# A change to a kernel

A Trainium2 kernel in raw Bass. Each change is traced through the code before it is run; then its result is given, and at the end why.

## The inputs

From the reference program:

~~~python
kernel_name = 'mk_gnn_ffn_d1_gnn_r8_44c12b'
~~~

The reference program's inputs, by name, type and shape:

~~~text
x: float32 [6250, 256]
src: int32 [106250]
dst: int32 [106250]
edge_type_400: int32 [106250]
L0_gnn_rel1: float32 [400, 256]
L0_gnn_W_in1: float32 [256, 256]
L0_gnn_W_out1: float32 [256, 256]
L0_gnn_W_loop1: float32 [256, 256]
L0_gnn_b1: float32 [256]
L0_gnn_rel2: float32 [400, 256]
L0_gnn_W_in2: float32 [256, 256]
L0_gnn_W_out2: float32 [256, 256]
L0_gnn_W_loop2: float32 [256, 256]
L0_gnn_b2: float32 [256]
L0_gnn_res: float32 [1]
L0_gnn_mu_w: float32 [256, 256]
L0_gnn_mu_b: float32 [256]
L0_ffn_Wr: float32 [256, 8]
L0_ffn_br: float32 [8]
L0_ffn_W1: float32 [8, 256, 512]
L0_ffn_b1: float32 [8, 512]
L0_ffn_W2: float32 [8, 512, 256]
L0_ffn_b2: float32 [8, 256]
L0_ffn_gamma: float32 [256]
L0_ffn_beta: float32 [256]
~~~

## The kernel

This version passes the check below. Parts that the changes do not touch are left out, as marked.

~~~python
from contextlib import ExitStack
import concourse.bass as bass
from concourse import mybir
ALU = mybir.AluOpType
ACT = mybir.ActivationFunctionType
F32 = mybir.dt.float32
I32 = mybir.dt.int32
U32 = mybir.dt.uint32
F32R = mybir.dt.float32r
AX_X = mybir.AxisListType.X
ds = bass.ds
P = 128
NODES, DIM = 6250, 256
DC = DIM // P
CHUNK = 2 * P
CHUNKS = -(-NODES // CHUNK)
NODES_PAD = CHUNKS * CHUNK
EDGES = 106250
HALF = EDGES // 2
GROUP = 4
RING = 16
GROUPS_IN_RING = RING // GROUP
TILES_HALF = -(-HALF // (P * RING)) * RING
TILES = 2 * TILES_HALF
GROUPS = TILES // GROUP
STEPS = TILES // RING
WIN = 64
HOT_ACT = 2
WINDOWS = -(-NODES // WIN)
ACC_W = NODES_PAD
assert NODES - 1 + WIN <= ACC_W
FAR = 16384
RELS = 400
FULL = RELS // P
REST = RELS - FULL * P
RCHUNKS = FULL + 1
assert 0 < REST and 2 * REST <= P
HID = 512
HC = HID // P
EXPERTS = 8
TOP = 2
EPS = 1e-5
BUFS = 4
CAPACITY = float(-(-NODES * 5 // (4 * EXPERTS)))
def wait_past(eng, sem, value):
    if not isinstance(value, int) or value > 0:
        eng.wait_ge(sem, value)
def wait_apart(eng, sem, value, passed):
    if not isinstance(value, int) or value > 0:
        eng.wait_ge(sem, value)
        eng.sem_inc(passed, 1)
def over_chunks(eng, *stages, ring=2):
    def turn(c, step, q):
        for lag, stage in stages:
            if not isinstance(c, int) or 0 <= c - lag < CHUNKS:
                stage(c - lag, (q - lag) % ring, step + (q - lag) // ring)
    last = max(lag for lag, _ in stages)
    assert last <= ring
    apart = 2 if last else 1
    for c in range(apart * ring):
        turn(c, c // ring, c % ring)
    with eng.Fori(apart, CHUNKS // ring) as i:
        for q in range(ring):
            turn(ring * i + q, i, q)
    for c in range(CHUNKS // ring * ring, CHUNKS + last):
        turn(c, c // ring, c % ring)
class Scope:
    def __init__(self, nc, ctx, name):
        self.nc, self.ctx, self.name = nc, ctx, name
    def sb(self, name, shape, dt=F32):
        return self.ctx.enter_context(self.nc.sbuf_tensor(f"{self.name}_{name}", shape, dt))
    def ps(self, name, shape, dt=F32):
        return self.ctx.enter_context(self.nc.psum_tensor(f"{self.name}_{name}", shape, dt))
    def sem(self, name):
        return self.ctx.enter_context(self.nc.semaphore(f"{self.name}_{name}"))
def rows_of(dram, c):
    return dram[ds(c * CHUNK, CHUNK), :].rearrange("(j p) d -> p j d", p=P)
def transposed(K, c, k):
    return K["acc"][:].rearrange("p n k -> p (n k)")[:, ds((c * DC + k) * CHUNK, CHUNK)]
def phase_setup(nc, K, x, dst_tiles, res, emb, emb_t):
    with ExitStack() as ctx:
        s = Scope(nc, ctx, "set")
        dst_i = s.sb("dst_i", [P, TILES], I32)
        neg = s.sb("neg", [P, TILES])
        real = s.sb("real", [P, TILES])
# ... lines 86 to 97 left out
        mv = s.sb("mv", [P, BUFS, 2, 2])
        rstd = s.sb("rstd", [P, BUFS, 2])
        tr = [s.ps(f"tr{b}", [P, DC, CHUNK]) for b in range(BUFS)]
# ... lines 101 to 106 left out
        x_in = [s.sem(f"x_in{b}") for b in range(BUFS)]
        stats_done = s.sem("stats_done")
        mv_done = s.sem("mv_done")
        rstd_half = s.sem("rstd_half")
        rstd_done = s.sem("rstd_done")
        emb_done = s.sem("emb_done")
        tr_done = s.sem("tr_done")
# ... lines 114 to 118 left out
        def _(sp):
            sp.dma_start(dst_i[:], dst_tiles).then_inc(dst_in, 16)
            sp.dma_start(K["res"][:], res.partition_broadcast(P)).then_inc(res_in, 16)
            def load(c, b, n):
                wait_past(sp, emb_done, c + 1 - BUFS)
                sp.dma_start(x_rows[:, b], rows_of(x, c)).then_inc(x_in[b], 16)
            def store(c, b, n):
                sp.wait_ge(emb_done, c + 1)
                sp.dma_start(rows_of(emb, c), e_rows[:, b]).then_inc(stored[b], 16)
                sp.wait_ge(copied, c + 1)
                sp.dma_start(emb_t[ds(c, 1)].rearrange("o p f -> p (o f)"),
                             e_t[:, b].rearrange("p k n -> p (k n)")).then_inc(stored[b], 16)
            over_chunks(sp, (0, load), (3, store), ring=BUFS)
            sp.wait_ge(res_in, 16)
            for b in range(BUFS):
                sp.wait_ge(stored[b], 32 * -(-(CHUNKS - b) // BUFS))
        @block.gpsimd
        def _(pool):
            pool.memset(K["ident"][:], 0.0).then_inc(consts, 1)
            pool.memset(K["ones_r"][:].bitcast(F32), 1.0).then_inc(consts, 1)
            pool.iota(K["type_of"][:], [[P, RCHUNKS]], base=0, channel_multiplier=1,
                      allow_small_or_imprecise_dtypes=True).then_inc(consts, 1)
            pool.memset(K["minus_half"][:], -0.5).then_inc(consts, 1)
            pool.memset(K["eps"][:], EPS).then_inc(consts, 1)
            pool.memset(K["zeros"][:], 0.0).then_inc(consts, 1)
            pool.iota(K["node_iota"][:], [[1, WIN]], base=0, channel_multiplier=0,
                      allow_small_or_imprecise_dtypes=True).then_inc(consts, 1)
            pool.iota(half_at[:], [[ACC_W, 2], [0, GROUPS // 2]], base=0, channel_multiplier=0,
                      allow_small_or_imprecise_dtypes=True).then_inc(consts, 1)
            pool.wait_ge(consts, 8)
            pool.affine_select(out=K["ident"][:], in_=K["ident"][:], compare_op=ALU.not_equal, fill=1.0,
                               base=0, pattern=[[-1, P]], channel_multiplier=1).then_inc(consts, 1)
            pool.wait_ge(chain, 5)
            pool.partition_all_reduce(group_max[:].rearrange("p h g -> p (h g)"),
                                      row_max[:].rearrange("p h g -> p (h g)"), P,
                                      bass.bass_isa.ReduceOp.max).then_inc(reduced, 1)
            def inverse_deviation(c, b, n):
                pool.wait_ge(mv_done, 2 * c + 2)
                wait_past(pool, emb_done, c + 1 - BUFS)
                pool.tensor_tensor(rstd[:, b], mv[:, b, :, 1], K["eps"][:], ALU.add).then_inc(rstd_half, 1)
                pool.wait_ge(rstd_half, c + 1)
                pool.tensor_tensor(rstd[:, b], rstd[:, b], K["minus_half"][:, 0:2], ALU.pow).then_inc(rstd_done, 1)
            over_chunks(pool, (0, inverse_deviation), ring=BUFS)
        @block.vector
        def _(dve):
# ... lines 164 to 173 left out
            def moments(c, b, n):
                dve.wait_ge(x_in[b], 16 * (n + 1))
                for j in range(2):
                    dve.bn_stats(stats[:, b, j], x_rows[:, b, j]).then_inc(stats_done, 1)
                wait_past(dve, emb_done, c + 1 - BUFS)
                for j in range(2):
                    wait_apart(dve, stats_done, 2 * c + 1 + j, passed)
                    dve.bn_aggr(mv[:, b, j], stats[:, b, j]).then_inc(mv_done, 1)
            def normalize(c, b, n):
                dve.wait_ge(rstd_done, c + 1)
                wait_past(dve, stored[b], 32 * n)
                wait_past(dve, tr_done, c + 1 - BUFS)
                for j in range(2):
                    ins = dve.tensor_scalar(e_rows[:, b, j], x_rows[:, b, j], mv[:, b, j, 0:1],
                                            rstd[:, b, j:j + 1], ALU.subtract, ALU.mult)
                ins.then_inc(emb_done, 1)
# ... lines 190 to 209 left out
        def _(pe):
            pe.wait_ge(consts, 9)
            def transpose(c, b, n):
                pe.wait_ge(emb_done, c + 1)
                wait_past(pe, copied, c + 1 - BUFS)
                for k in range(DC):
                    for j in range(2):
                        ins = pe.transpose(tr[b][:, k, j * P:(j + 1) * P],
                                           e_rows[:, b, j, k * P:(k + 1) * P], K["ident"][:])
                ins.then_inc(tr_done, 1)
            over_chunks(pe, (0, transpose), ring=BUFS)
        @block.scalar
        def _(act):
            def copy(c, b, n):
                act.wait_ge(tr_done, c + 1)
                wait_past(act, stored[b], 32 * n)
                act.copy(e_t[:, b], tr[b][:]).then_inc(copied, 1)
            def clear(c, b, n):
                for h in range(2):
                    act.copy(K["acc"][:, ds(h * ACC_W + c * CHUNK, CHUNK), :], K["zeros"][:]).then_inc(zeroed, 1)
                act.copy(K["deg"][:, ds(c * CHUNK, CHUNK)], K["zeros"][:, :, 0]).then_inc(zeroed, 1)
            act.wait_ge(consts, 8)
            over_chunks(act, (0, copy), (0, clear), ring=BUFS)
def over_groups(eng, *stages):
    def turn(i, q):
        for lag, stage in stages:
# ... lines 236 to 248 left out
    first = layer == 0
# ... lines 250 to 295 left out
        def _(sp):
            def load(g, q, i):
                if q % 2 == 0:
                    for k in (q, q + 1):
                        wait_past(sp, gathered[k], 16 * GROUP * i)
                    sp.dma_start(src_i[:, q // 2], src_idx[ds(2 * i + q // 2, 1)].rearrange("o p k -> p (o k)"))\
                      .then_inc(src_in[q // 2], 16)
                wait_past(sp, hot_done, g - 1)
                wait_past(sp, hot_act, g - 1)
                sp.dma_start(typ[:, q % 2], types[ds(g * GROUP * P, GROUP * P)].partition_broadcast(P))\
                  .then_inc(typ_in[q % 2], 16)
            over_groups(sp, (0, load))
        @block.gpsimd
        def _(pool):
            def gather(g, q, i):
                if isinstance(g, int) and g == GROUPS_IN_RING - 1:
                    pool.wait_ge(rel_split, 3)
                wait_apart(pool, lo_done, g + 1 - GROUPS_IN_RING, passed)
                if q % 2 == 0:
                    wait_apart(pool, src_in[q // 2], 16 * (i + 1), passed)
                for t in range(GROUP * q, GROUP * (q + 1)):
                    at = src_i[:, t // (RING // 2), t % (RING // 2):t % (RING // 2) + 1]
                    pool.indirect_dma_start(xg[:, t, :], None, nodes,
                                            bass.IndirectOffsetOnAxis(ap=at, axis=0)).then_inc(gathered[q], 16)
            over_groups(pool, (0, gather))
        @block.scalar
        def _(act):
            act.dma_start(rel_sb[:, 0:FULL, :], rel[0:FULL * P, :].rearrange("(c p) d -> p c d", p=P))\
               .then_inc(rel_in, 16)
            act.wait_ge(rel_zero, 1)
            for at in (0, 32):
                act.dma_start(rel_sb[at:at + REST, FULL, :], rel[FULL * P:RELS, :]).then_inc(rel_in, 16)
            def high(g, q, i):
                act.wait_ge(messages, g + 1)
                wait_past(act, summed, g - 1)
                act.copy(m_hi[:, q % 2, :, 0:DIM], xg[:, GROUP * q:GROUP * (q + 1), :]).then_inc(hi_done, 1)
            def one_hot(g, q, i):
                act.wait_ge(typ_in[q % 2], 16 * ((2 * i + q // 2) + 1))
                wait_past(act, rel_done, g - 1)
                for c in range(HOT_ACT):
                    act.activation(hot[:, q % 2, c], typ[:, q % 2], ACT.Abs,
                                   bias=K["minus_type"][:, c:c + 1]).then_inc(distances, 1)
                for c in range(HOT_ACT):
                    act.wait_ge(distances, HOT_ACT * g + c + 1)
                    ins = act.activation(hot[:, q % 2, c], hot[:, q % 2, c].bitcast(F32), ACT.Relu,
                                         bias=1.0, scale=-1.0)
                ins.then_inc(hot_act, 1)
            def copy_sums(g, q, i):
                act.wait_ge(summed, g + 1)
                wait_past(act, turned, g - 1)
                act.copy(sums_sb[:, q % 2], sums[q % 2][0:WIN, :]).then_inc(sums_copied, 1)
            widest = act.value_load(K["span"][0:1, 0:1], min_val=0, max_val=2 * FAR)
            with act.If(widest < WIN):
                over_groups(act, (4, copy_sums), (0, one_hot), (2, high))
            with act.Else():
                over_groups(act, (0, one_hot), (2, high))
# ... lines 352 to 377 left out
            def low(g, q, i):
                dve.wait_ge(hi_done, g + 1)
                wait_past(dve, summed, g - 1)
                dve.tensor_tensor(m_lo[:, q % 2], xg[:, GROUP * q:GROUP * (q + 1), :],
                                  m_hi[:, q % 2, :, 0:DIM].bitcast(F32),
                                  ALU.subtract).then_inc(lo_done, 1)
# ... lines 384 to 499 left out
def phase_dense(nc, K, layer, prev_t, next_t, next_rows, W_in, W_out, W_loop, b, tail=None):
    first = layer == 0
    with ExitStack() as ctx:
# ... lines 503 to 510 left out
        tr = [s.ps(f"tr{k}", [P, 2, DIM]) for k in range(2)]
        rows = s.sb("rows", [P, 2, 2, DIM])
        w_in = s.sem("w_in")
        prev_in = [s.sem(f"prev_in{k}") for k in range(2)]
        clamped = s.sem("clamped")
        normed = s.sem("normed")
        scaled_done = s.sem("scaled_done")
        cleared = s.sem("cleared")
        lin_done = s.sem("lin_done")
        tanh_done = s.sem("tanh_done")
        h_done = s.sem("h_done")
        tr_done = s.sem("tr_done")
        rows_done = s.sem("rows_done")
        rows_out = [s.sem(f"rows_out{k}") for k in range(2)]
        t_out = [s.sem(f"t_out{k}") for k in range(2)]
        if not first:
            x, mu_w, mu_b, x2_dram, xl_dram = tail
            mu_sb = s.sb("mu_w", [P, DC, DIM])
            mub_sb = s.sb("mu_b", [P, DIM])
# ... lines 530 to 532 left out
            mv = s.sb("mv", [P, 2, 2, 2])
            rstd = s.sb("rstd", [P, 2, 2])
# ... lines 535 to 538 left out
            x2_done = s.sem("x2_done")
            stats_done = s.sem("stats_done")
            mv_done = s.sem("mv_done")
            rstd_half = s.sem("rstd_half")
            rstd_done = s.sem("rstd_done")
            cols_done = s.sem("cols_done")
            x2_out = [s.sem(f"x2_out{k}") for k in range(2)]
        n_w = 3 + 1 + (0 if first else 2)
        passed = s.sem("passed")
        block = ctx.enter_context(nc.Block())
        @block.sync
        def _(sp):
            for k, w in enumerate((W_in, W_out, W_loop)):
                sp.dma_start(w_sb[:, k], w.rearrange("(c p) m -> p c m", p=P)).then_inc(w_in, 16)
            sp.dma_start(b_sb[:], b.rearrange("(c p) -> p c", p=P),
                         allow_slow_non_contiguous=True).then_inc(w_in, 16)
            if not first:
                sp.dma_start(mu_sb[:], mu_w.rearrange("(c p) m -> p c m", p=P)).then_inc(w_in, 16)
                sp.dma_start(mub_sb[:], mu_b.partition_broadcast(P)).then_inc(w_in, 16)
            def load(c, b, n):
                wait_past(sp, h_done, c - 1)
                sp.dma_start(prev[:, b].rearrange("p k n -> p (k n)"),
                             prev_t[ds(c, 1)].rearrange("o p f -> p (o f)")).then_inc(prev_in[b], 16)
                if not first:
                    wait_past(sp, x2_done, c - 1)
                    sp.dma_start(xb[:, b], rows_of(x, c)).then_inc(x_in[b], 16)
            def store_t(c, b, n):
                sp.wait_ge(h_done, c + 1)
                sp.dma_start(next_t[ds(c, 1)].rearrange("o p f -> p (o f)"),
                             h_t[:, b].rearrange("p k n -> p (k n)")).then_inc(t_out[b], 16)
            def store_rows(c, b, n):
                sp.wait_ge(rows_done, c + 1)
                sp.dma_start(rows_of(next_rows, c), rows[:, b]).then_inc(rows_out[b], 16)
            def store_x2(c, b, n):
                sp.wait_ge(x2_done, c + 1)
                sp.dma_start(rows_of(x2_dram, c), x2[:, b]).then_inc(x2_out[b], 16)
                sp.wait_ge(rows_done, c + 1)
                sp.dma_start(rows_of(xl_dram, c), rows[:, b]).then_inc(rows_out[b], 16)
            if first:
                over_chunks(sp, (0, load), (1, store_t), (2, store_rows))
            else:
                over_chunks(sp, (0, load), (2, store_x2))
            for k in range(2):
                times = (CHUNKS + 1 - k) // 2
                sp.wait_ge(rows_out[k], 16 * times)
                sp.wait_ge(t_out[k] if first else x2_out[k], 16 * times)
        @block.gpsimd
        def _(pool):
            if first:
                def clear(c, b, n):
                    pool.wait_ge(scaled_done, 2 * c + 2)
                    for h in range(2):
                        pool.tensor_copy(K["acc"][:, ds(h * ACC_W + c * CHUNK, CHUNK), :], K["zeros"][:]).then_inc(cleared, 1)
                over_chunks(pool, (0, clear))
                return
            pool.wait_ge(w_in, 16 * n_w)
            def add_bias(c, b, n):
                pool.wait_ge(x_in[b], 16 * (n + 1))
                pool.tensor_tensor(xb[:, b], xb[:, b], mub_sb[:].unsqueeze(1).to_broadcast([P, 2, DIM]),
                                   ALU.add).then_inc(xb_done, 1)
            def inverse_deviation(c, b, n):
                pool.wait_ge(mv_done, 2 * c + 2)
                wait_past(pool, rows_done, c - 1)
                pool.tensor_tensor(rstd[:, b], mv[:, b, :, 1], K["eps"][:], ALU.add).then_inc(rstd_half, 1)
                pool.wait_ge(rstd_half, c + 1)
                pool.tensor_tensor(rstd[:, b], rstd[:, b], K["minus_half"][:, 0:2], ALU.pow).then_inc(rstd_done, 1)
            over_chunks(pool, (0, add_bias), (2, inverse_deviation))
        @block.vector
        def _(dve):
            def scale(c, b, n):
                norm = K["deg"][:, ds(c * CHUNK, CHUNK)]
                if first:
                    dve.tensor_scalar(norm, norm, 1.0, None, ALU.max).then_inc(clamped, 1)
                    wait_apart(dve, clamped, c + 1, passed)
                    dve.reciprocal(norm, norm).then_inc(normed, 1)
                    dve.wait_ge(normed, c + 1)
# ... lines 615 to 629 left out
            def second_norm(c, b, n):
                dve.wait_ge(mu_done, c + 1)
                dve.wait_ge(xb_done, c + 1)
                wait_past(dve, x2_out[b], 16 * n)
                dve.tensor_tensor(x2[:, b], xb[:, b], mu[b][:], ALU.add).then_inc(x2_done, 1)
                dve.wait_ge(x2_done, c + 1)
                for j in range(2):
                    dve.bn_stats(stats[:, b, j], x2[:, b, j]).then_inc(stats_done, 1)
                for j in range(2):
                    wait_apart(dve, stats_done, 2 * c + 1 + j, passed)
                    dve.bn_aggr(mv[:, b, j], stats[:, b, j]).then_inc(mv_done, 1)
                dve.wait_ge(rstd_done, c + 1)
                wait_past(dve, tr_done, c - 1)
                wait_past(dve, rows_out[b], 16 * n)
                for j in range(2):
# ... lines 645 to 653 left out
        def _(pe):
# ... lines 655 to 683 left out
                ins.then_inc(mu_done, 1)
            def to_columns(c, b, n):
                pe.wait_ge(rows_done, c + 1)
                wait_past(pe, cols_done, 2 * c - 2)
                for k in range(DC):
                    for j in range(2):
                        ins = pe.transpose(tr[b][:, k, j * P:(j + 1) * P], rows[:, b, j, k * P:(k + 1) * P],
                                           K["ident"][:])
                ins.then_inc(tr_done, 1)
# ... lines 693 to 697 left out
        def _(act):
            act.wait_ge(w_in, 16 * n_w)
            def tanh(c, b, n):
                act.wait_ge(lin_done, c + 1)
                wait_past(act, h_done, c - 1)
                for m in range(DC):
                    act.activation(th[:, b, m], lin[b][:, m, :], ACT.Tanh, bias=b_sb[:, m:m + 1]).then_inc(tanh_done, 1)
            def copy_rows(c, b, n):
                act.wait_ge(tr_done, c + 1)
                wait_past(act, rows_out[b], 16 * n)
                act.copy(rows[:, b], tr[b][:]).then_inc(rows_done, 1)
            def copy_columns(c, b, n):
                act.wait_ge(tr_done, c + 1)
                whole = not isinstance(c, int) or (c + 1) * CHUNK <= NODES
                real = CHUNK if whole else NODES - c * CHUNK
                for k in range(DC):
                    act.activation(transposed(K, c, k)[:, 0:real], tr[b][:, k, 0:real], ACT.Copy,
                                   accum_out=K["node_sums"][:, k, ds(c, 1)]).then_inc(cols_done, 1)
                    if not whole:
                        act.copy(transposed(K, c, k)[:, real:], tr[b][:, k, real:]).then_inc(cols_done, 1)
            if first:
                over_chunks(act, (0, tanh), (1, copy_rows))
            else:
                over_chunks(act, (0, tanh), (2, copy_columns))
def phase_ffn(nc, K, x2_dram, xl_dram, Wr, br, W1, b1, W2, b2, gamma, beta, out):
    with ExitStack() as ctx:
        s = Scope(nc, ctx, "ffn")
        area = K["acc"][:].rearrange("p n k -> p (n k)")
        used = NODES_PAD * DC
        def carve(*shape):
            nonlocal used
            size = 1
            for n in shape:
                size *= n
            part = area[:, used:used + size]
            used += size
            if len(shape) == 2:
                return part.rearrange("p (a b) -> p a b", a=shape[0])
            return part.rearrange("p (a b c) -> p a b c", a=shape[0], b=shape[1])
        U = TOP * HC
        w1 = carve(TOP, DC, HID)
        w2 = carve(TOP, HC, DIM)
        hid = carve(2, U, CHUNK)
        b2_sb = carve(TOP, DIM)
        affine = carve(3, DIM)
        xl = s.sb("xl", [P, 2, 2, DIM])
        x2 = s.sb("x2", [P, 2, 2, DIM])
        y = s.sb("y", [P, 2, 2, DIM])
        o = s.sb("o", [P, 2, 2, DIM])
        mean_b = carve(DC, P)
        b1_sb = s.sb("b1", [P, TOP, HC])
        wr_sb = s.sb("wr", [P, DC, EXPERTS])
        br_sb = s.sb("br", [P, EXPERTS])
# ... lines 751 to 757 left out
        top_i = s.sb("top_i", [P, 8], U32)
        w_top = s.sb("w_top", [P, TOP])
        stats = s.sb("stats", [P, 2, 2, 6])
        mv = s.sb("mv", [P, 2, 2, 2])
        rstd = s.sb("rstd", [P, 2, 2])
        up = [s.ps(f"up{k}", [P, 512]) for k in range(4)]
        down = [s.ps(f"down{k}", [P, 2, DIM]) for k in range(2)]
# ... lines 765 to 769 left out
        shifted = s.sem("shifted")
        exp_done = s.sem("exp_done")
        top_ready = s.sem("top_ready")
        experts_in = s.sem("experts_in")
        weighted = s.sem("weighted")
        rows_in = [s.sem(f"rows_in{k}") for k in range(2)]
        biased = s.sem("biased")
        up_done = s.sem("up_done")
        gelu_done = s.sem("gelu_done")
        down_done = s.sem("down_done")
        y_done = s.sem("y_done")
        stats_done = s.sem("stats_done")
        mv_done = s.sem("mv_done")
        rstd_half = s.sem("rstd_half")
        rstd_done = s.sem("rstd_done")
        z_done = s.sem("z_done")
        g_done = s.sem("g_done")
# ... lines 787 to 791 left out
        def _(sp):
            sp.dma_start(wr_sb[:], Wr.rearrange("(c p) e -> p c e", p=P)).then_inc(small_in, 16)
            sp.dma_start(br_sb[:], br.partition_broadcast(P)).then_inc(small_in, 16)
            sp.dma_start(affine[:, 0], gamma.partition_broadcast(P)).then_inc(small_in, 16)
            sp.dma_start(affine[:, 1], beta.partition_broadcast(P)).then_inc(small_in, 16)
            sp.wait_ge(top_ready, 1)
            for k in range(TOP):
                e = sp.value_load(top_i[0:1, k:k + 1], min_val=0, max_val=EXPERTS - 1)
                sp.dma_start(w1[:, k], W1[ds(e, 1)].rearrange("o (c p) f -> p (o c) f", p=P)).then_inc(experts_in, 16)
                sp.dma_start(w2[:, k], W2[ds(e, 1)].rearrange("o (c p) d -> p (o c) d", p=P)).then_inc(experts_in, 16)
                sp.dma_start(b1_sb[:, k], b1[ds(e, 1)].rearrange("o (c p) -> p (o c)", p=P),
                             allow_slow_non_contiguous=True).then_inc(experts_in, 16)
                sp.dma_start(b2_sb[:, k], b2[ds(e, 1)].rearrange("o d -> (o d)").partition_broadcast(P)).then_inc(experts_in, 16)
            def load(c, b, n):
                wait_past(sp, o_done, c - 1)
                sp.dma_start(xl[:, b], rows_of(xl_dram, c)).then_inc(rows_in[b], 16)
                sp.dma_start(x2[:, b], rows_of(x2_dram, c)).then_inc(rows_in[b], 16)
            def store(c, b, n):
                sp.wait_ge(o_done, c + 1)
                sp.dma_start(rows_of(out, c), o[:, b]).then_inc(stored[b], 16)
            over_chunks(sp, (0, load), (2, store))
            for k in range(2):
                sp.wait_ge(stored[k], 16 * ((CHUNKS + 1 - k) // 2))
        @block.gpsimd
        def _(pool):
            pool.wait_ge(small_in, 64)
            pool.wait_ge(weighted, 4)
            def add_bias(c, b, n):
                pool.wait_ge(rows_in[b], 32 * (n + 1))
                pool.tensor_tensor(xl[:, b], xl[:, b], affine[:, 2].unsqueeze(1).to_broadcast([P, 2, DIM]),
                                   ALU.add).then_inc(biased, 1)
                pool.tensor_tensor(x2[:, b], x2[:, b], affine[:, 1].unsqueeze(1).to_broadcast([P, 2, DIM]),
                                   ALU.add).then_inc(biased, 1)
            def inverse_deviation(c, b, n):
                pool.wait_ge(mv_done, 2 * c + 2)
                wait_past(pool, z_done, 2 * c - 2)
                pool.tensor_tensor(rstd[:, b], mv[:, b, :, 1], K["eps"][:], ALU.add).then_inc(rstd_half, 1)
                pool.wait_ge(rstd_half, c + 1)
                pool.tensor_tensor(rstd[:, b], rstd[:, b], K["minus_half"][:, 0:2], ALU.pow).then_inc(rstd_done, 1)
            over_chunks(pool, (0, add_bias), (0, inverse_deviation))
        @block.vector
        def _(dve):
            links = 0
            def link(ins):
                nonlocal links
                links += 1
                ins.then_inc(routed, 1)
                dve.wait_ge(routed, links)
# ... lines 840 to 858 left out
            link(dve.max(top[:], rw[:]))
            dve.max_index(top_i[:], top[:], rw[:]).then_inc(top_ready, 1)
            dve.tensor_tensor(lg[:, 0:1], top[:, 1:2], top[:, 0:1], ALU.subtract).then_inc(shifted, 1)
            dve.wait_ge(exp_done, 3)
            link(dve.tensor_scalar(one[:, 3:4], ex[:, 0:1], 1.0, None, ALU.add))
            link(dve.reciprocal(w_top[:, 0:1], one[:, 3:4]))
            link(dve.tensor_tensor(w_top[:, 1:2], ex[:, 0:1], w_top[:, 0:1], ALU.mult))
            dve.wait_ge(experts_in, 128)
            for k in range(TOP):
                dve.tensor_scalar(w2[:, k], w2[:, k], w_top[:, k:k + 1], None, ALU.mult).then_inc(weighted, 1)
            dve.tensor_scalar(affine[:, 2], b2_sb[:, 0], w_top[:, 0:1], None, ALU.mult).then_inc(weighted, 1)
            dve.wait_ge(weighted, 3)
            dve.scalar_tensor_tensor(affine[:, 2], b2_sb[:, 1], w_top[:, 1:2], affine[:, 2], ALU.mult,
                                     ALU.add).then_inc(weighted, 1)
            def moments(c, b, n):
                dve.wait_ge(down_done, c + 1)
                dve.wait_ge(biased, 2 * c + 2)
                dve.tensor_tensor(y[:, b], down[b][:], xl[:, b], ALU.add).then_inc(y_done, 1)
                dve.wait_ge(y_done, c + 1)
                for j in range(2):
                    dve.bn_stats(stats[:, b, j], y[:, b, j]).then_inc(stats_done, 1)
                for j in range(2):
                    wait_apart(dve, stats_done, 2 * c + 1 + j, passed)
                    dve.bn_aggr(mv[:, b, j], stats[:, b, j]).then_inc(mv_done, 1)
            def finish(c, b, n):
                dve.wait_ge(rstd_done, c + 1)
                for j in range(2):
                    dve.tensor_scalar(y[:, b, j], y[:, b, j], mv[:, b, j, 0:1], rstd[:, b, j:j + 1],
                                      ALU.subtract, ALU.mult).then_inc(z_done, 1)
                dve.wait_ge(z_done, 2 * c + 2)
                dve.tensor_tensor(y[:, b], y[:, b], affine[:, 0].unsqueeze(1).to_broadcast([P, 2, DIM]),
                                  ALU.mult).then_inc(g_done, 1)
                dve.wait_ge(g_done, c + 1)
                wait_past(dve, stored[b], 16 * n)
                dve.tensor_tensor(o[:, b], y[:, b], x2[:, b], ALU.add).then_inc(o_done, 1)
            over_chunks(dve, (1, finish), (0, moments))
        @block.tensor
        def _(pe):
            pe.wait_ge(mean_ready, 1)
            pe.wait_ge(small_in, 64)
            for k in range(DC):
                ins = pe.matmul(route[:, 0:EXPERTS], mean_b[:, k], wr_sb[:, k], start=(k == 0), stop=(k == DC - 1))
            ins.then_inc(logits_done, 1)
            pe.wait_ge(experts_in, 128)
            pe.wait_ge(weighted, 2)
            def widen(c, b, n):
                for u in range(U):
                    wait_past(pe, gelu_done, U * c + u - 3)
                    for k in range(DC):
                        ins = pe.matmul(up[u % 4][:, 0:CHUNK], w1[:, u // HC, k, (u % HC) * P:(u % HC + 1) * P],
                                        transposed(K, c, k), start=(k == 0), stop=(k == DC - 1))
                    ins.then_inc(up_done, 1)
            def narrow(c, b, n):
                pe.wait_ge(gelu_done, U * (c + 1))
                wait_past(pe, y_done, c - 1)
                for j in range(2):
                    for u in range(U):
                        ins = pe.matmul(down[b][:, j, :], hid[:, b, u, j * P:(j + 1) * P], w2[:, u // HC, u % HC],
                                        start=(u == 0), stop=(u == U - 1))
                ins.then_inc(down_done, 1)
            over_chunks(pe, (0, widen), (1, narrow))
        @block.scalar
        def _(act):
            for turn in range(2):
                act.wait_ge(shifted, turn + 1)
                act.activation(ex[:], lg[:], ACT.Exp).then_inc(exp_done, 1)
            act.wait_ge(shifted, 3)
            act.activation(ex[:, 0:1], lg[:, 0:1], ACT.Exp).then_inc(exp_done, 1)
            act.wait_ge(experts_in, 128)
            def gelu(c, b, n):
                wait_past(act, down_done, c - 1)
                for u in range(U):
                    act.wait_ge(up_done, U * c + u + 1)
                    act.activation(hid[:, b, u], up[u % 4][:, 0:CHUNK], ACT.Gelu,
                                   bias=b1_sb[:, u // HC, u % HC:u % HC + 1]).then_inc(gelu_done, 1)
            over_chunks(act, (0, gelu))
def build(nc, a, out):
    emb = nc.dram_tensor("emb", [NODES_PAD, DIM], F32, kind="Internal").ap()
    emb_t = nc.dram_tensor("emb_t", [CHUNKS, P, DC * CHUNK], F32, kind="Internal").ap()
    h = nc.dram_tensor("h", [NODES_PAD, DIM], F32, kind="Internal").ap()
    h_t = nc.dram_tensor("h_t", [CHUNKS, P, DC * CHUNK], F32, kind="Internal").ap()
    x2 = nc.dram_tensor("x2", [NODES_PAD, DIM], F32, kind="Internal").ap()
    xl = nc.dram_tensor("xl", [NODES_PAD, DIM], F32, kind="Internal").ap()
    with ExitStack() as ctx:
        K = {}
        def keep(name, shape, dt=F32):
            K[name] = ctx.enter_context(nc.sbuf_tensor(name, shape, dt))
        keep("ident", [P, P])
        keep("ones_r", [P, P], F32R)
        keep("type_of", [P, RCHUNKS])
        keep("minus_type", [P, RCHUNKS])
# ... lines 950 to 952 left out
        keep("node_iota", [P, WIN])
        keep("res", [P, 1])
        keep("node_sums", [P, DC, CHUNKS])
        keep("acc", [P, 2 * ACC_W, DC])
        keep("deg", [P, ACC_W])
        with ExitStack() as edge_tables:
            for name, shape, dt in (("dst", [P, TILES], F32), ("dst_rel", [P, TILES], F32),
                                    ("base", [P, GROUPS], I32), ("acc_at", [P, GROUPS], I32),
                                    ("half_at", [P, GROUPS], I32), ("span", [P, 1], I32)):
                K[name] = edge_tables.enter_context(nc.sbuf_tensor(name, shape, dt))
# ... lines 963 to 971 left out
def kernel(**inputs):
# ... lines 973 to 989 left out
    for name, v in arrays.items():
        feeds[f"in_{name}"] = v
        args[name] = nc.dram_tensor(f"in_{name}", v.shape, mybir.dt.from_np(v.dtype), kind="ExternalInput").ap()
    out = nc.dram_tensor("out", [NODES_PAD, DIM], F32, kind="ExternalOutput").ap()
# ... lines 994 to 997 left out
~~~

## The check

Each version is built for the chip and then run in the instruction-level simulator with its race detector on. The run must end, and the outputs must be finite and agree with the reference within bounds. A version can fail by a data race, a semaphore race, a deadlock, NaN or inf, wrong values, a read of memory that it has not written, or a refusal by the build. The simulator fills memory that was never written with NaN and refuses most reads of bytes that still belong to an earlier tile.

## Change 1, to the kernel above

~~~diff
--- before.py
+++ after.py
@@ -75,8 +75,10 @@
         return self.ctx.enter_context(self.nc.semaphore(f"{self.name}_{name}"))
 def rows_of(dram, c):
     return dram[ds(c * CHUNK, CHUNK), :].rearrange("(j p) d -> p j d", p=P)
-def transposed(K, c, k):
-    return K["acc"][:].rearrange("p n k -> p (n k)")[:, ds((c * DC + k) * CHUNK, CHUNK)]
+def product(pe, out, a, b, first=True, last=True):
+    pe.matmul(out, a[1], b[0], start=first, stop=False)
+    pe.matmul(out, a[0], b[1], start=False, stop=False)
+    return pe.matmul(out, a[0], b[0], start=False, stop=last)
 def phase_setup(nc, K, x, dst_tiles, res, emb, emb_t):
     with ExitStack() as ctx:
         s = Scope(nc, ctx, "set")
@@ -541,10 +543,17 @@
             mv_done = s.sem("mv_done")
             rstd_half = s.sem("rstd_half")
             rstd_done = s.sem("rstd_done")
+            cols = s.sb("cols", [P, 2, DC, CHUNK])
             cols_done = s.sem("cols_done")
+            cols_hi = s.sem("cols_hi")
+            cols_lo = s.sem("cols_lo")
             x2_out = [s.sem(f"x2_out{k}") for k in range(2)]
         n_w = 3 + 1 + (0 if first else 2)
         passed = s.sem("passed")
+        def part(k, c):
+            return K["ln_parts"][:, k, ds(c, 1)].rearrange("p o k n -> p (o k) n")
+        def copies(c):
+            return DC * (c + 1) + (DC if isinstance(c, int) and (c + 1) * CHUNK > NODES else 0)
         block = ctx.enter_context(nc.Block())
         @block.sync
         def _(sp):
@@ -602,7 +611,12 @@
                 pool.tensor_tensor(rstd[:, b], mv[:, b, :, 1], K["eps"][:], ALU.add).then_inc(rstd_half, 1)
                 pool.wait_ge(rstd_half, c + 1)
                 pool.tensor_tensor(rstd[:, b], rstd[:, b], K["minus_half"][:, 0:2], ALU.pow).then_inc(rstd_done, 1)
-            over_chunks(pool, (0, add_bias), (2, inverse_deviation))
+            def columns_low(c, b, n):
+                pool.wait_ge(cols_done, copies(c))
+                pool.wait_ge(cols_hi, c + 1)
+                pool.tensor_tensor(part(1, c), cols[:, b], part(0, c).bitcast(F32),
+                                   ALU.subtract).then_inc(cols_lo, 1)
+            over_chunks(pool, (0, add_bias), (2, inverse_deviation), (2, columns_low))
         @block.vector
         def _(dve):
             def scale(c, b, n):
@@ -684,7 +698,7 @@
                 ins.then_inc(mu_done, 1)
             def to_columns(c, b, n):
                 pe.wait_ge(rows_done, c + 1)
-                wait_past(pe, cols_done, 2 * c - 2)
+                wait_past(pe, cols_hi, c - 1)
                 for k in range(DC):
                     for j in range(2):
                         ins = pe.transpose(tr[b][:, k, j * P:(j + 1) * P], rows[:, b, j, k * P:(k + 1) * P],
@@ -708,13 +722,15 @@
                 act.copy(rows[:, b], tr[b][:]).then_inc(rows_done, 1)
             def copy_columns(c, b, n):
                 act.wait_ge(tr_done, c + 1)
+                wait_past(act, cols_lo, c - 1)
                 whole = not isinstance(c, int) or (c + 1) * CHUNK <= NODES
                 real = CHUNK if whole else NODES - c * CHUNK
                 for k in range(DC):
-                    act.activation(transposed(K, c, k)[:, 0:real], tr[b][:, k, 0:real], ACT.Copy,
+                    act.activation(cols[:, b, k, 0:real], tr[b][:, k, 0:real], ACT.Copy,
                                    accum_out=K["node_sums"][:, k, ds(c, 1)]).then_inc(cols_done, 1)
                     if not whole:
-                        act.copy(transposed(K, c, k)[:, real:], tr[b][:, k, real:]).then_inc(cols_done, 1)
+                        act.copy(cols[:, b, k, real:], tr[b][:, k, real:]).then_inc(cols_done, 1)
+                act.copy(part(0, c), tr[b][:]).then_inc(cols_hi, 1)
             if first:
                 over_chunks(act, (0, tanh), (1, copy_rows))
             else:
@@ -722,29 +738,34 @@
 def phase_ffn(nc, K, x2_dram, xl_dram, Wr, br, W1, b1, W2, b2, gamma, beta, out):
     with ExitStack() as ctx:
         s = Scope(nc, ctx, "ffn")
-        area = K["acc"][:].rearrange("p n k -> p (n k)")
-        used = NODES_PAD * DC
-        def carve(*shape):
+        U = TOP * HC
+        area = K["in_deg"][:]
+        used = 0
+        def carve(*shape, part):
             nonlocal used
             size = 1
             for n in shape:
                 size *= n
-            part = area[:, used:used + size]
+            at = part[:, used:used + size]
             used += size
-            if len(shape) == 2:
-                return part.rearrange("p (a b) -> p a b", a=shape[0])
-            return part.rearrange("p (a b c) -> p a b c", a=shape[0], b=shape[1])
-        U = TOP * HC
-        w1 = carve(TOP, DC, HID)
-        w2 = carve(TOP, HC, DIM)
-        hid = carve(2, U, CHUNK)
-        b2_sb = carve(TOP, DIM)
-        affine = carve(3, DIM)
+            names = " ".join("abc"[:len(shape)])
+            return at.rearrange(f"p ({names}) -> p {names}", **dict(zip("abc", shape[:-1])))
+        w1 = [carve(TOP, DC, HID, part=area) for _ in range(2)]
+        w2 = [carve(TOP, HC, DIM, part=area), s.sb("w2_lo", [P, TOP, HC, DIM], F32R)[:]]
+        mean_b = s.sb("mean_b", [P, DC, P])[:]
+        work = s.sb("work", [P, TOP * (HC * DIM + DC * HID)])[:]
+        used = 0
+        w2_raw = carve(TOP, HC, DIM, part=work)
+        w1_raw = carve(TOP, DC, HID, part=work)
+        used = 0
+        y = carve(2, 2, DIM, part=work)
+        o = carve(2, 2, DIM, part=work)
+        full = carve(2, U // 2, CHUNK, part=work)
+        hid = [s.sb(f"hid{k}", [P, 2, U, CHUNK], F32R) for k in range(2)]
+        b2_sb = s.sb("b2", [P, TOP, DIM])
+        affine = s.sb("affine", [P, 3, DIM])
         xl = s.sb("xl", [P, 2, 2, DIM])
         x2 = s.sb("x2", [P, 2, 2, DIM])
-        y = s.sb("y", [P, 2, 2, DIM])
-        o = s.sb("o", [P, 2, 2, DIM])
-        mean_b = carve(DC, P)
         b1_sb = s.sb("b1", [P, TOP, HC])
         wr_sb = s.sb("wr", [P, DC, EXPERTS])
         br_sb = s.sb("br", [P, EXPERTS])
@@ -770,12 +791,17 @@
         shifted = s.sem("shifted")
         exp_done = s.sem("exp_done")
         top_ready = s.sem("top_ready")
+        w1_in = s.sem("w1_in")
+        w1_split = s.sem("w1_split")
+        w2_split = s.sem("w2_split")
         experts_in = s.sem("experts_in")
         weighted = s.sem("weighted")
         rows_in = [s.sem(f"rows_in{k}") for k in range(2)]
         biased = s.sem("biased")
         up_done = s.sem("up_done")
         gelu_done = s.sem("gelu_done")
+        hid_hi = s.sem("hid_hi")
+        hid_lo = s.sem("hid_lo")
         down_done = s.sem("down_done")
         y_done = s.sem("y_done")
         stats_done = s.sem("stats_done")
@@ -795,12 +821,14 @@
             sp.dma_start(affine[:, 0], gamma.partition_broadcast(P)).then_inc(small_in, 16)
             sp.dma_start(affine[:, 1], beta.partition_broadcast(P)).then_inc(small_in, 16)
             sp.wait_ge(top_ready, 1)
-            for k in range(TOP):
-                e = sp.value_load(top_i[0:1, k:k + 1], min_val=0, max_val=EXPERTS - 1)
-                sp.dma_start(w1[:, k], W1[ds(e, 1)].rearrange("o (c p) f -> p (o c) f", p=P)).then_inc(experts_in, 16)
-                sp.dma_start(w2[:, k], W2[ds(e, 1)].rearrange("o (c p) d -> p (o c) d", p=P)).then_inc(experts_in, 16)
+            chosen = [sp.value_load(top_i[0:1, k:k + 1], min_val=0, max_val=EXPERTS - 1) for k in range(TOP)]
+            for k, e in enumerate(chosen):
+                sp.dma_start(w1_raw[:, k], W1[ds(e, 1)].rearrange("o (c p) f -> p (o c) f", p=P)).then_inc(w1_in, 16)
+            for k, e in enumerate(chosen):
                 sp.dma_start(b1_sb[:, k], b1[ds(e, 1)].rearrange("o (c p) -> p (o c)", p=P),
-                             allow_slow_non_contiguous=True).then_inc(experts_in, 16)
+                             allow_slow_non_contiguous=True).then_inc(w1_in, 16)
+            for k, e in enumerate(chosen):
+                sp.dma_start(w2_raw[:, k], W2[ds(e, 1)].rearrange("o (c p) d -> p (o c) d", p=P)).then_inc(experts_in, 16)
                 sp.dma_start(b2_sb[:, k], b2[ds(e, 1)].rearrange("o d -> (o d)").partition_broadcast(P)).then_inc(experts_in, 16)
             def load(c, b, n):
                 wait_past(sp, o_done, c - 1)
@@ -863,13 +891,24 @@
             link(dve.tensor_scalar(one[:, 3:4], ex[:, 0:1], 1.0, None, ALU.add))
             link(dve.reciprocal(w_top[:, 0:1], one[:, 3:4]))
             link(dve.tensor_tensor(w_top[:, 1:2], ex[:, 0:1], w_top[:, 0:1], ALU.mult))
-            dve.wait_ge(experts_in, 128)
+            dve.wait_ge(w1_split, 1)
+            dve.tensor_tensor(w1[1], w1_raw, w1[0].bitcast(F32), ALU.subtract).then_inc(w1_split, 1)
+            dve.wait_ge(experts_in, 64)
             for k in range(TOP):
-                dve.tensor_scalar(w2[:, k], w2[:, k], w_top[:, k:k + 1], None, ALU.mult).then_inc(weighted, 1)
+                dve.tensor_scalar(w2_raw[:, k], w2_raw[:, k], w_top[:, k:k + 1], None, ALU.mult).then_inc(weighted, 1)
             dve.tensor_scalar(affine[:, 2], b2_sb[:, 0], w_top[:, 0:1], None, ALU.mult).then_inc(weighted, 1)
             dve.wait_ge(weighted, 3)
             dve.scalar_tensor_tensor(affine[:, 2], b2_sb[:, 1], w_top[:, 1:2], affine[:, 2], ALU.mult,
                                      ALU.add).then_inc(weighted, 1)
+            dve.wait_ge(w2_split, 1)
+            dve.tensor_tensor(w2[1], w2_raw, w2[0].bitcast(F32), ALU.subtract).then_inc(w2_split, 1)
+            def low(half):
+                def stage(c, b, n):
+                    dve.wait_ge(hid_hi, 2 * c + half + 1)
+                    at = slice(half * U // 2, (half + 1) * U // 2)
+                    dve.tensor_tensor(hid[1][:, b, at], full[:, half], hid[0][:, b, at].bitcast(F32),
+                                      ALU.subtract).then_inc(hid_lo, 1)
+                return stage
             def moments(c, b, n):
                 dve.wait_ge(down_done, c + 1)
                 dve.wait_ge(biased, 2 * c + 2)
@@ -891,7 +930,7 @@
                 dve.wait_ge(g_done, c + 1)
                 wait_past(dve, stored[b], 16 * n)
                 dve.tensor_tensor(o[:, b], y[:, b], x2[:, b], ALU.add).then_inc(o_done, 1)
-            over_chunks(dve, (1, finish), (0, moments))
+            over_chunks(dve, (1, low(1)), (2, moments), (0, low(0)), (2, finish))
         @block.tensor
         def _(pe):
             pe.wait_ge(mean_ready, 1)
@@ -899,22 +938,26 @@
             for k in range(DC):
                 ins = pe.matmul(route[:, 0:EXPERTS], mean_b[:, k], wr_sb[:, k], start=(k == 0), stop=(k == DC - 1))
             ins.then_inc(logits_done, 1)
-            pe.wait_ge(experts_in, 128)
-            pe.wait_ge(weighted, 2)
+            pe.wait_ge(w1_split, 2)
             def widen(c, b, n):
                 for u in range(U):
                     wait_past(pe, gelu_done, U * c + u - 3)
                     for k in range(DC):
-                        ins = pe.matmul(up[u % 4][:, 0:CHUNK], w1[:, u // HC, k, (u % HC) * P:(u % HC + 1) * P],
-                                        transposed(K, c, k), start=(k == 0), stop=(k == DC - 1))
+                        ins = product(pe, up[u % 4][:, 0:CHUNK],
+                                      [w[:, u // HC, k, (u % HC) * P:(u % HC + 1) * P] for w in w1],
+                                      [K["ln_parts"][:, part, ds(c, 1), k].rearrange("p o n -> p (o n)") for part in range(2)],
+                                      k == 0, k == DC - 1)
                     ins.then_inc(up_done, 1)
             def narrow(c, b, n):
-                pe.wait_ge(gelu_done, U * (c + 1))
+                pe.wait_ge(hid_lo, 2 * c + 2)
                 wait_past(pe, y_done, c - 1)
+                if isinstance(c, int) and c == 0:
+                    pe.wait_ge(w2_split, 2)
                 for j in range(2):
                     for u in range(U):
-                        ins = pe.matmul(down[b][:, j, :], hid[:, b, u, j * P:(j + 1) * P], w2[:, u // HC, u % HC],
-                                        start=(u == 0), stop=(u == U - 1))
+                        ins = product(pe, down[b][:, j, :], [h[:, b, u, j * P:(j + 1) * P] for h in hid],
+                                      [w[:, u // HC, u % HC] for w in w2],
+                                      u == 0, u == U - 1)
                 ins.then_inc(down_done, 1)
             over_chunks(pe, (0, widen), (1, narrow))
         @block.scalar
@@ -924,14 +967,26 @@
                 act.activation(ex[:], lg[:], ACT.Exp).then_inc(exp_done, 1)
             act.wait_ge(shifted, 3)
             act.activation(ex[:, 0:1], lg[:, 0:1], ACT.Exp).then_inc(exp_done, 1)
-            act.wait_ge(experts_in, 128)
-            def gelu(c, b, n):
-                wait_past(act, down_done, c - 1)
-                for u in range(U):
-                    act.wait_ge(up_done, U * c + u + 1)
-                    act.activation(hid[:, b, u], up[u % 4][:, 0:CHUNK], ACT.Gelu,
-                                   bias=b1_sb[:, u // HC, u % HC:u % HC + 1]).then_inc(gelu_done, 1)
-            over_chunks(act, (0, gelu))
+            act.wait_ge(w1_in, 64)
+            act.copy(w1[0], w1_raw).then_inc(w1_split, 1)
+            act.wait_ge(weighted, 2)
+            act.copy(w2[0], w2_raw).then_inc(w2_split, 1)
+            def gelu(half):
+                def stage(c, b, n):
+                    wait_past(act, hid_lo, 2 * c + half - 1)
+                    for v in range(U // 2):
+                        u = half * U // 2 + v
+                        act.wait_ge(up_done, U * c + u + 1)
+                        act.activation(full[:, half, v], up[u % 4][:, 0:CHUNK], ACT.Gelu,
+                                       bias=b1_sb[:, u // HC, u % HC:u % HC + 1]).then_inc(gelu_done, 1)
+                return stage
+            def high(half):
+                def stage(c, b, n):
+                    act.wait_ge(gelu_done, U * c + (half + 1) * U // 2)
+                    wait_past(act, down_done, c - 1)
+                    act.copy(hid[0][:, b, half * U // 2:(half + 1) * U // 2], full[:, half]).then_inc(hid_hi, 1)
+                return stage
+            over_chunks(act, (0, gelu(0)), (1, high(1)), (0, gelu(1)), (0, high(0)))
 def build(nc, a, out):
     emb = nc.dram_tensor("emb", [NODES_PAD, DIM], F32, kind="Internal").ap()
     emb_t = nc.dram_tensor("emb_t", [CHUNKS, P, DC * CHUNK], F32, kind="Internal").ap()
@@ -943,6 +998,12 @@
         K = {}
         def keep(name, shape, dt=F32):
             K[name] = ctx.enter_context(nc.sbuf_tensor(name, shape, dt))
+        at_acc = nc.sbuf_base
+        keep("acc", [P, 2 * ACC_W, DC])
+        at_deg = nc.sbuf_base
+        keep("deg", [P, ACC_W])
+        K["ln_parts"] = nc.alloc_sbuf_tensor_at("ln_parts", [P, 2, CHUNKS, DC, CHUNK], F32R, offset=at_acc)
+        K["in_deg"] = nc.alloc_sbuf_tensor_at("in_deg", [P, ACC_W], F32R, offset=at_deg)
         keep("ident", [P, P])
         keep("ones_r", [P, P], F32R)
         keep("type_of", [P, RCHUNKS])
@@ -953,8 +1014,6 @@
         keep("node_iota", [P, WIN])
         keep("res", [P, 1])
         keep("node_sums", [P, DC, CHUNKS])
-        keep("acc", [P, 2 * ACC_W, DC])
-        keep("deg", [P, ACC_W])
         with ExitStack() as edge_tables:
             for name, shape, dt in (("dst", [P, TILES], F32), ("dst_rel", [P, TILES], F32),
                                     ("base", [P, GROUPS], I32), ("acc_at", [P, GROUPS], I32),
~~~

### Trace

1. Hunks in order.
- `transposed` goes; `product` (three matmuls, high/low parts) comes.
- Dense layer 1: new buffer `cols`, semaphores `cols_hi` and `cols_lo`, helpers `part` and `copies`.
- Pool gains `columns_low` at lag 2; PE `to_columns` waits on `cols_hi`; ACT `copy_columns` writes `cols`, then `part(0, c)`.
- FFN: weights carved from `in_deg`; `work` shared by raw weights and `y`, `o`, `full`; `hid` doubled.
- New semaphores `w1_in`, `w1_split`, `w2_split`, `hid_hi`, `hid_lo`; loads reordered; DVE, PE and ACT stages changed.
- Build: `acc` and `deg` allocated first, with `ln_parts` and `in_deg` placed over them.

2. Alias sizes. `acc` is 2·6400·2·4 = 102400 bytes; `ln_parts` is 2·25·2·256·4 = 102400. `part(0, c)` covers words 512c to 512c+511, which is half 0 of chunk c in `acc`; `part(1, c)` starts at 12800+512c, which is half 1 of the same chunk. `in_deg` matches `deg` at 25600 bytes. It holds w1 high and low (2048 words each) and w2 high (2048): 6144 of 6400 words. The offsets are taken from `nc.sbuf_base` just before each `keep`.

3. Does layer 1 overwrite sums that it still needs? `part(0, c)` is written after `act.wait_ge(tr_done, c + 1)`, downstream of chunk c's linear output, rows and transpose. Layer 0's `clear` overwrites both halves of chunk c after `scaled_done`, 2c+2, so scaling copies them out. Pool's half-1 write waits on `cols_hi`, c+1, which is later still. Only chunk c is overwritten, so chunk c+1 stays intact. In layer 1, `deg` is read but not overwritten until the FFN block.

4. Counts in `copies`. Chunks 0 to 23 give two increments each, 48. Chunk 24 has real = 6250−6144 = 106 and gives four: 52. `copies(24)` = 2·25+2 = 52. With lag 2 the loop covers stage chunks 2 to 21, and 22 to 24 come from the tail as integers, so the `isinstance` test sees chunk 24. The two copies fill all 256 columns of `cols`, so no unwritten word reaches the subtraction.

5. Reuse in dense. `cols` slot b is rewritten after `cols_lo` reaches c−1, meaning chunk c−2 was read. PE rewrites `tr[b]` after `cols_hi` reaches c−1; that copy follows the two accumulating copies on ACT, whose queue the Trainium skill calls strict FIFO. PE's old wait on `cols_done` is therefore covered.

6. Can `columns_low` hang Pool? At turn c it runs `add_bias(c)`, `inverse_deviation(c-2)`, `columns_low(c-2)`. The last needs ACT's `copy_columns(c-2)` at ACT turn c, hence `tanh(c)`, and the normalisation of c−2, whose `rstd_done` Pool has just produced. `tanh(c)` needs `scale(c)` on DVE. If DVE's `second_norm` has lag 2, all of this sits at turns up to c and no edge returns to a later Pool item. The lines giving DVE's lag are left out; Pool's lag-2 `inverse_deviation` and SP's lag-2 `store_x2` do not conflict with it. Not fully closed by printed lines.

7. FFN start-up. `w1_in` gets 2+2 DMAs = 64, and `experts_in` also 64. ACT waits `w1_in` 64, writes `w1[0]`, and raises `w1_split` to 1; DVE waits 1, writes `w1[1]`, and raises it to 2; PE waits 2. The increments are strictly chained, so no wait is met by an alternative one. DVE then scales `w2_raw` after 64; ACT waits `weighted` 2 and copies high; DVE waits `w2_split` 1 and subtracts. DVE waits for nothing from PE here, so ACT's wait before its gelus ends. `b1_sb` is covered by `w1_in`, `b2_sb` by `experts_in`.

8. `work` has 4096 words: w2_raw 0–2047, w1_raw 2048–4095; y 0–1023, o 1024–2047, full 2048–4095. Does `full` overwrite w1_raw too early? The first gelu waits `up_done`, raised by PE after `w1_split` 2, behind both readers. Does `y` overwrite w2_raw? `moments(0)` waits `down_done` 1, and narrow(0) waits `w2_split` 2, behind both readers. `o` follows `y`.

9. `hid_hi` order on ACT. Turn 0: gelu0(0), gelu1(0), high0(0) gives 1. Turn 1: gelu0(1), high1(0) gives 2, gelu1(1), high0(1) gives 3. So high0(c) is 2c+1 and high1(c) is 2c+2, as `low` expects. DVE yields low0(0)=1, low1(0)=2, low0(1)=3. gelu0(c) waits 2c−1, which is low0(c−1), before rewriting `full[:, 0]`; gelu1(c) waits 2c, which is low1(c−1). high1(c−1) reads `full[:, 1]` ahead of gelu1(c) on ACT. The own-engine `gelu_done` targets, 8c+4 and 8c+8, precede each high copy.

10. Middle trip, turn 10. PE widen(10) frees the bank of its fifth product with gelu 81, from gelu0(10); it does not need gelu1(10). ACT gelu0(10) needs `hid_lo` 19, made in DVE turn 9. high1(9) needs `down_done` 8, from narrow(7). DVE low1(9) then gives 20, freeing gelu1(10) and PE narrow(9). moments(8) needs narrow(8), run at PE turn 9 after `hid_lo` 18. low0(10) waits 21 from high0(10), whose `down_done` 9 is narrow(8). finish(8) needs `rstd_done` 9 from Pool, after moments(8). SP load(10) waits `o_done` 9, finish(8), while moments(8) needs only load(8), which waited finish(6). No cycle. The last turns (c = 25, 26) run low1(24), narrow(24), moments(24) and finish(24).

11. Slots under lag 2. DVE runs finish(c−2) before moments(c), and its waits by then on `rstd_done`, `z_done` and, in moments(c−1), `y_done` cover the readers of `mv`, `stats` and `y`; finish waits `stored[b]` for `o`. `hid[0]` waits `down_done`, and `hid[1]` follows through `hid_hi`. narrow(c) waits `y_done` c−1 before refilling `down[b]`. `xl` and `x2` are reloaded after `o_done` c−1.

12. Operands. Both matmul operands are F32R, written under F32R names by ACT, DVE or Pool; Pool's sources are `cols` and `ln_parts`, both SBUF. `product` sets start only on the first matmul of a group, and each group finishes before the next start in its bank. The dropped low·low term is tiny. Whether the builder accepts a Pool F32R result, the Trainium skill does not say.

13. Space. FFN's large tensors: 8192+1024+16384+32768+2048+3072+4096+4096 = 71680 bytes. With 128000 for `acc` and `deg` and a few KiB of constants this is near 204000, against roughly 212992 usable: over 5 KiB spare. Dense grows by 4096 only.

14. Weighing. No printed line shows a fault. The riskiest new access is `full` and `y` over the raw weights, closed by `pe.wait_ge(w1_split, 2)` and `pe.wait_ge(w2_split, 2)`. Remaining doubt lies in the builder's F32R aliases and the unseen DVE lag. The forecast is a pass.

Verdict before the run: it passes the check (chance of passing: 82 in 100).

### Result

The version was refused by the build.

~~~text
AssertionError: SBUF tensor ln_parts_49 offset=16481 not aligned to 32
  line 1053, in kernel: build(nc, args, out)
  line 1005, in build: K["ln_parts"] = nc.alloc_sbuf_tensor_at("ln_parts", [P, 2, CHUNKS, DC, CHUNK], F32R, offset=at_acc)
~~~

## Trying a fix

The build refuses `ln_parts` because the offset given to it, 16481, is not a multiple of 32: 515·32 is 16480, so it lies one byte past a boundary. The number comes from `at_acc = nc.sbuf_base`, read before `keep("acc", ...)`. That value is the end of what is already allocated, not the start of `acc`; the allocator likely rounds it up to 16512 for `acc` itself. The change's explicit placement repeats the raw value instead. A repair has to supply the aligned address where `acc` begins, so that both names cover the same 102400 bytes. Rounding up does so without moving `acc`. `at_deg = nc.sbuf_base` makes the same assumption; it holds only because 102400 is a multiple of 32, so it is rounded too.

~~~diff
--- before.py
+++ after.py
@@ -999,7 +999,7 @@
         def keep(name, shape, dt=F32):
             K[name] = ctx.enter_context(nc.sbuf_tensor(name, shape, dt))
-        at_acc = nc.sbuf_base
+        at_acc = -(-nc.sbuf_base // 32) * 32
         keep("acc", [P, 2 * ACC_W, DC])
-        at_deg = nc.sbuf_base
+        at_deg = -(-nc.sbuf_base // 32) * 32
         keep("deg", [P, ACC_W])
         K["ln_parts"] = nc.alloc_sbuf_tensor_at("ln_parts", [P, 2, CHUNKS, DC, CHUNK], F32R, offset=at_acc)
~~~

The offsets become 16512 and, if `acc` starts there, 118912; both are multiples of 32, and 16512 is also a multiple of 128, so a coarser rounding up to that would agree. No tensor grows. The risk is what the refusal hid: the builder's handling of the F32R aliases, the space in the FFN block, and the left-out lag of DVE in the dense phase. The printed waits order the reuse, so a pass is likelier. Chance of passing: 79 in 100.

The patched version stopped with an error in the simulator.

~~~text
RuntimeError: Attempt to wait on semaphore #118 ffn_o_done but uncleared and last updated by set_stored1
~~~

### A second try, on top of the first

The alignment refusal is gone; the build now ends, and a fault hidden behind it shows. SP's `wait_past(sp, o_done, c - 1)` meets semaphore #118, which still holds counts of `set_stored1`: the phases release semaphores without clearing them, and `o_done` got a used one. Released numbers are likely handed out again only when fresh ones run out. The change allocates seven more: `cols_hi`, `cols_lo`, `w1_in`, `w1_split`, `w2_split`, `hid_hi`, `hid_lo`. A repair by fresh numbers alone has to give seven back. In printed code, layer 1 uses none of `clamped`, `normed`, `cleared` and the two `t_out`: five. In the FFN, `g_done` can count in `z_done` (three per chunk, all DVE), and `rstd_half` in `rstd_done` (two per chunk, both Pool): two.

~~~diff
--- before.py
+++ after.py
@@ -515,8 +515,8 @@
         w_in = s.sem("w_in")
         prev_in = [s.sem(f"prev_in{k}") for k in range(2)]
-        clamped = s.sem("clamped")
-        normed = s.sem("normed")
+        clamped = s.sem("clamped") if first else None
+        normed = s.sem("normed") if first else None
         scaled_done = s.sem("scaled_done")
-        cleared = s.sem("cleared")
+        cleared = s.sem("cleared") if first else None
         lin_done = s.sem("lin_done")
         tanh_done = s.sem("tanh_done")
@@ -525,5 +525,5 @@
         rows_done = s.sem("rows_done")
         rows_out = [s.sem(f"rows_out{k}") for k in range(2)]
-        t_out = [s.sem(f"t_out{k}") for k in range(2)]
+        t_out = [s.sem(f"t_out{k}") for k in range(2)] if first else None
         if not first:
             x, mu_w, mu_b, x2_dram, xl_dram = tail
@@ -807,8 +807,6 @@
         stats_done = s.sem("stats_done")
         mv_done = s.sem("mv_done")
-        rstd_half = s.sem("rstd_half")
         rstd_done = s.sem("rstd_done")
         z_done = s.sem("z_done")
-        g_done = s.sem("g_done")
         o_done = s.sem("o_done")
         stored = [s.sem(f"stored{k}") for k in range(2)]
@@ -853,7 +851,7 @@
             def inverse_deviation(c, b, n):
                 pool.wait_ge(mv_done, 2 * c + 2)
-                wait_past(pool, z_done, 2 * c - 2)
-                pool.tensor_tensor(rstd[:, b], mv[:, b, :, 1], K["eps"][:], ALU.add).then_inc(rstd_half, 1)
-                pool.wait_ge(rstd_half, c + 1)
+                wait_past(pool, z_done, 3 * c - 3)
+                pool.tensor_tensor(rstd[:, b], mv[:, b, :, 1], K["eps"][:], ALU.add).then_inc(rstd_done, 1)
+                pool.wait_ge(rstd_done, 2 * c + 1)
                 pool.tensor_tensor(rstd[:, b], rstd[:, b], K["minus_half"][:, 0:2], ALU.pow).then_inc(rstd_done, 1)
             over_chunks(pool, (0, add_bias), (0, inverse_deviation))
@@ -921,12 +919,12 @@
                     dve.bn_aggr(mv[:, b, j], stats[:, b, j]).then_inc(mv_done, 1)
             def finish(c, b, n):
-                dve.wait_ge(rstd_done, c + 1)
+                dve.wait_ge(rstd_done, 2 * c + 2)
                 for j in range(2):
                     dve.tensor_scalar(y[:, b, j], y[:, b, j], mv[:, b, j, 0:1], rstd[:, b, j:j + 1],
                                       ALU.subtract, ALU.mult).then_inc(z_done, 1)
-                dve.wait_ge(z_done, 2 * c + 2)
+                dve.wait_ge(z_done, 3 * c + 2)
                 dve.tensor_tensor(y[:, b], y[:, b], affine[:, 0].unsqueeze(1).to_broadcast([P, 2, DIM]),
-                                  ALU.mult).then_inc(g_done, 1)
-                dve.wait_ge(g_done, c + 1)
+                                  ALU.mult).then_inc(z_done, 1)
+                dve.wait_ge(z_done, 3 * c + 3)
                 wait_past(dve, stored[b], 16 * n)
                 dve.tensor_tensor(o[:, b], y[:, b], x2[:, b], ALU.add).then_inc(o_done, 1)
~~~

Seven allocations fewer restore the total of the passing kernel, so `o_done` should be fresh again. The merged counts stay on one engine each: Pool's add for chunk c+1 waits for `moments(c+1)`, which DVE issues after `finish(c)`, and DVE itself waits for 3c+3 before it goes on. The risk is a left-out line that uses one of the five names in layer 1, or numbers handed out otherwise. Both look less likely than a pass. Chance of passing: 77 in 100.

The patched version passed the check.

The run confirms that the aligned offsets build and that the check passes with seven semaphores fewer; it was not run on a chip. It does not prove the allocator's order: "the phases release semaphores without clearing them" is read from one semaphore, and the rest is a guess. The patch cures both faults in this kernel, but it clears no semaphore: it only allocates fewer, so a later change that adds some could meet a used one again. Pool's merged wait also covers the gamma product of chunk c−2, which its wait on `mv_done` already ordered: DVE waits for that product in `finish(c - 2)` before it issues `moments(c)`. `rstd_half` in `phase_dense` could be merged likewise.

## Why change 1 failed

The rule comes from the build's message: a tensor placed by explicit offset must start on a 32-byte boundary. The end of the last allocation need not lie on one. Before the change the printed lines placed nothing by offset; they viewed `K["acc"]` through `rearrange`, so the allocator's alignment covered every view.

The second rule comes from the simulator: a wait must not meet a semaphore that still carries counts from an earlier owner. The smaller number of semaphores likely kept the earlier kernel from it.

On a chip. The build refuses this version, so no program exists and nothing reaches a chip.

The trace in hindsight. Step 2 went wrong. It compared sizes, 102400 with 102400, and then noted "The offsets are taken from `nc.sbuf_base` just before each `keep`" without asking whether that value is where `acc` will start. "which is half 0 of chunk c in `acc`" thus assumed a common start that the code did not establish. `at_acc` is handed on with no rounding, which calls for asking what alignment it has. The Trainium skill's SBUF page, under operand start alignment, asks for a multiple of 4 bytes for fp32, and nothing printed gave even that.

Step 1 lists the new semaphores, steps 3, 5, 7 and 9 check their counts, and step 13 adds up space, but no step counts semaphores as a limited resource or asks whether a new one starts cleared. The kernel's many scopes, each taking its own, gave reason to ask.

Step 14's "No printed line shows a fault" and its forecast of a pass were wrong: the `at_acc` line is printed. Its doubt about "the builder's F32R aliases" did not reach their offset, and the patched version passes with those aliases and with Pool's F32R result.

To carry over. When a tensor is placed by explicit offset over another one, check that the offset is the aligned start the allocator will give, not just that the sizes match: a base read before the allocation may still be unrounded. When a change adds semaphores, count them too: a reused one may still hold old counts.
